# A change to a kernel

A Trainium2 kernel in raw Bass. Each change is traced through the code before it is run; then its result is given, and at the end why.

## The inputs

From the reference program:

~~~python
kernel_name = 'mk_macaron_d1_jaxref_r4_ecbefa'
_drawn_inputs = setup_inputs
def setup_inputs(seed: int=0):
    np.random.seed(seed)
    _w = jnp.asarray
    def _L0_attn_setup():
        import jax, jax.numpy as jnp
        import numpy as np
        EPS = 1.1920929e-07
        def _rms(x):
            return x * jax.lax.rsqrt(jnp.mean(x * x, axis=-1, keepdims=True) + EPS)
        key = jax.random.key(seed)
        k0, k1, k2, k3 = jax.random.split(key, 4)
        B, S, D, DFF = (4, 512, 512, 2048)
        x = jax.random.normal(k0, (B, S, D), dtype=jnp.float32)
        w_qkv = jax.random.normal(k1, (3 * D, D), dtype=jnp.float32) * 0.02
        w_swiglu = jax.random.normal(k2, (2 * DFF, D), dtype=jnp.float32) * 0.02
        w_out = jax.random.normal(k3, (D, DFF), dtype=jnp.float32) * 0.02
        return {'x': x, 'w_qkv': w_qkv, 'w_swiglu': w_swiglu, 'w_out': w_out}
    _L0_attn_in = _L0_attn_setup()
    def _L0_ffn_setup():
        import jax, jax.numpy as jnp
        import numpy as np
        K = 2
        SCALING = 16.0 / 16.0
        key = jax.random.key(seed)
        ks = jax.random.split(key, 7)
        B, T, D, O, E, R = (2, 1024, 512, 512, 8, 16)
        return {'x': jax.random.normal(ks[0], (B, T, D), dtype=jnp.float32), 'W': jax.random.normal(ks[1], (O, D), dtype=jnp.float32) * (1.0 / np.sqrt(D)), 'b': jax.random.normal(ks[2], (O,), dtype=jnp.float32) * 0.02, 'lora_A': jax.random.normal(ks[3], (E, R, D), dtype=jnp.float32) * (1.0 / np.sqrt(D)), 'lora_B': jax.random.normal(ks[4], (E, O, R), dtype=jnp.float32) * 0.02, 'gate_w': jax.random.normal(ks[5], (E, D), dtype=jnp.float32) * 0.02, 'gate_b': jax.random.normal(ks[6], (E,), dtype=jnp.float32) * 0.02}
    _L0_ffn_in = _L0_ffn_setup()
    _d = {'L0_attn_x': _L0_attn_in['x'], 'L0_attn_w_qkv': _L0_attn_in['w_qkv'], 'L0_attn_w_swiglu': _L0_attn_in['w_swiglu'], 'L0_attn_w_out': _L0_attn_in['w_out'], 'L0_ffn_W': _L0_ffn_in['W'], 'L0_ffn_b': _L0_ffn_in['b'], 'L0_ffn_lora_A': _L0_ffn_in['lora_A'], 'L0_ffn_lora_B': _L0_ffn_in['lora_B'], 'L0_ffn_gate_w': _L0_ffn_in['gate_w'], 'L0_ffn_gate_b': _L0_ffn_in['gate_b']}
    _x0 = _d['L0_attn_x']
    _d['L0_attn_x'] = jax.random.normal(jax.random.fold_in(jax.random.key(seed), 1), (4, 1024, 512), dtype=_x0.dtype)
    del _x0
    return _d
def setup_inputs(seed=0):
    import zlib
    import numpy as np
    out = dict(_drawn_inputs(seed))
    spreads = {}
    factors = {'L0_attn_w_qkv': 8.0,
     'L0_attn_w_swiglu': 8.0,
     'L0_attn_w_out': 8.0,
     'L0_ffn_b': 4.645,
     'L0_ffn_gate_b': 23.551}
    for name, (base, spread) in spreads.items():
        noise = np.random.default_rng([zlib.crc32(name.encode()), seed]).standard_normal(out[name].shape)
        drawn = base * np.exp(spread * noise) if base else spread * noise
        out[name] = jnp.asarray(drawn.astype(out[name].dtype))
    for name, factor in factors.items():
        out[name] = (out[name] * factor).astype(out[name].dtype)
    return out
~~~

## The kernel

This version passes the check below. Parts that the changes do not touch are left out, as marked.

~~~python
from contextlib import ExitStack
import numpy as np
import concourse.bass as bass
from concourse import mybir
from concourse.alu_op_type import AluOpType as ALU
F32 = mybir.dt.float32
F32R = mybir.dt.float32r
U32 = mybir.dt.uint32
ACT = mybir.ActivationFunctionType
P = 128
D = 512
KT = D // P
E, R = 8, 16
ER = E * R
AG = ER + E
DFF = 2048
NF = DFF // P
TOKENS = 4096
SEQ = 1024
CHUNK = 512
TPC = CHUNK // P
NCH = TOKENS // CHUNK
CPS = SEQ // CHUNK
LN_EPS = 1e-5
RMS_EPS = 1.1920929e-07
SUM_EPS = 1e-6
O_AG = 0
O_B = O_AG + KT * AG
O_W = O_B + D
O_K = O_W + KT * D
O_V = O_K + KT * D
O_Q = O_V + KT * D
RES = O_Q + KT * D
PIECES = 8
PIECE = RES // PIECES
assert PIECE * PIECES == RES and PIECES % 2 == 0
REC = 2 * D + D
PART = 512
SLOTS = {
    0: ["T1"], 2: ["AG1"], 3: ["SK", "LN3"], 4: ["TG1"], 5: ["T3"], 6: ["WB1"], 7: ["AG3"], 8: ["T2"],
    9: ["TG3"], 10: ["K"], 11: ["V"], 12: ["Q"], 13: ["TW", "LN1"], 14: ["TWV", "TE"], 15: ["WB3", "Y"],
}
STAGE1 = ("SK", "LN1", "T1", "AG1", "TG1", "WB1", "T2", "K", "V", "Q", "TW", "TWV", "TE", "Y")
STAGE3 = ("LN3", "T3", "AG3", "TG3", "WB3")
def chunk_items(with1, with3, first=False):
    for f in range(NF):
        t = f // TPC
        if f == 0:
            main = [[] if first else ["out_a"], [] if first else ["out_b"], ["gate"], ["up"]]
        elif f == 1 and first:
            main = [["gate"], ["out_a"], ["up"], ["out_b"]]
        else:
            main = [["gate"], ["out_a"], ["up"], ["out_b"]]
        for q in range(4):
            for name in main[q]:
                yield name, f, t
            if q < 3:
                yield f"split{q}", f, t
            for name in SLOTS.get(4 * (f % TPC) + q, ()):
                if (name in STAGE1 and with1) or (name in STAGE3 and with3) or (name == "SK" and t == 0):
                    yield name, f, t
def build_program(nc, x, resident, stream, half_bias, gate_bias, consts, out):
    with ExitStack() as ctx:
        def sb(name, shape, dt=F32):
            return ctx.enter_context(nc.sbuf_tensor(name, shape, dt))
        def bank(name):
            return ctx.enter_context(nc.psum_tensor(name, [P, 512], F32))
        def sem(name):
            return ctx.enter_context(nc.semaphore(name))
        res_hi, res_lo = sb("res_hi", [P, RES], F32R), sb("res_lo", [P, RES], F32R)
        raw = [sb(f"raw{i}", [P, REC]) for i in range(2)]
# ... lines 72 to 78 left out
        x0 = [sb(f"x0_{i}", [P, D]) for i in range(2)]
        x1 = sb("x1", [P, D])
# ... lines 81 to 83 left out
        w_tok, wv_tok, eq_tok = sb("w_tok", [P, D]), sb("wv_tok", [P, D]), sb("eq_tok", [P, D])
        cum_w, cum_wv, yf = sb("cum_w", [P, D]), sb("cum_wv", [P, D]), sb("yf", [P, D])
        carry_w, carry_wv = sb("carry_w", [P, KT]), sb("carry_wv", [P, KT])
# ... lines 87 to 89 left out
        norm = {k: sb(f"norm{k}", [P, D]) for k in (1, 2, 3)}
        xt_hi = {k: sb(f"xt_hi{k}", [P, D], F32R) for k in (1, 2, 3)}
        xt_lo = {k: sb(f"xt_lo{k}", [P, D], F32R) for k in (1, 2, 3)}
        bn6 = {k: sb(f"bn6_{k}", [P, 6]) for k in (1, 2, 3)}
        mv = {k: sb(f"mv{k}", [P, 2]) for k in (1, 2, 3)}
        ve = {k: sb(f"ve{k}", [P, 2]) for k in (1, 2, 3)}
        rs = {k: sb(f"rs{k}", [P, 2]) for k in (1, 2, 3)}
# ... lines 97 to 107 left out
        gt_hi = {k: sb(f"gt_hi{k}", [P, P], F32R) for k in (1, 3)}
        gt_lo = {k: sb(f"gt_lo{k}", [P, P], F32R) for k in (1, 3)}
# ... lines 110 to 113 left out
        bank_g, bank_u = bank("bank_g"), bank("bank_u")
        bank_o = [bank(f"bank_o{t}") for t in range(TPC)]
        bank_x = [bank("bank_x0"), bank("bank_x1")]
        BANK = {"T1": 0, "AG1": 0, "TG1": 0, "WB1": 0, "T2": 0, "K": 0, "V": 1, "Q": 0, "TW": 1,
                "TWV": 0, "TE": 1, "T3": 1, "AG3": 1, "TG3": 1, "WB3": 1}
        S = {}
        for name in (
            "const_loaded", "bias_ready", "const_ready", "res_hi_ready", "res_lo_ready",
# ... lines 122 to 136 left out
        raw_loaded = [sem("raw0_loaded"), sem("raw1_loaded")]
        x_loaded = [sem("x0_loaded"), sem("x1_loaded")]
        out_stored = [sem(f"out_stored{t}") for t in range(TPC)]
        def after(eng, name, count):
            if not (isinstance(count, int) and count <= 0):
                eng.wait_ge(S[name], count)
        def apart(eng):
            eng.nop(nofuse=True)
# ... lines 145 to 152 left out
            def end(self):
                assert self.done == self.per, (self.done, self.per)
        def f32(ap):
            return ap.bitcast(F32)
        def sp_load_record(sp, f, ring):
            sp.dma_start(raw[ring][:, :], stream[f % NF]).then_inc(raw_loaded[ring], 16)
        def sp_item(sp, name, f, t, c, last):
            j, m = c + 1, 4 * (c - 1) + t
            if name == "gate" and not (last and f == NF - 1):
                after(sp, "rec_hi_ready", 3 * (NF * c + f + 1))
                after(sp, "rec_lo_ready", 3 * (NF * c + f + 1))
                sp_load_record(sp, f + 2, f % 2)
            elif name == "T1":
                sp_load_x(sp, 4 * j + t, t)
            elif name == "WB3":
                sp_store(sp, m, t, (c - 1) if isinstance(c, int) else None, PAR[0])
        def sp_load_x(sp, n, t):
            after(sp, "x1_ready", n)
            sp.dma_start(x0[(t + 1) % 2][:, :], x[bass.ds((n + 1) * P, P), :]).then_inc(x_loaded[(t + 1) % 2], 16)
        PAR = [0]
# ... lines 173 to 190 left out
        def res_need(end):
            return -(-end // PIECE)
        def pe_item(pe, name, f, t, c, par):
# ... lines 194 to 221 left out
                               rec_hi[ring][:, 2 * D:REC], rec_lo[ring][:, 2 * D:REC], f == 1, f == 0)
                last.then_inc(S["out_done"], 1)
            elif name in STAGE1:
                pe_stage1(pe, name, n, m)
            elif name in STAGE3:
                pe_stage3(pe, name, n, m)
        def pe_stage1(pe, name, n, m):
            if name not in BANK:
                return
            b = bank_x[BANK[name]]
            if name == "T1":
                after(pe, "cumwv_ready", n)
                after(pe, "norm1", n + 1)
                pe_transpose4(pe, b, norm[1]).then_inc(S["t1_done"], 1)
            elif name == "AG1":
# ... lines 237 to 251 left out
            elif name == "K":
                pe.wait_ge(S["res_lo_ready"], res_need(O_V))
                after(pe, "xt_lo2", n + 1)
                pe_from_x(pe, 2, b[:, :], O_K, D).then_inc(S["k_done"], 1)
            elif name == "V":
                pe.wait_ge(S["res_lo_ready"], res_need(O_Q))
                after(pe, "den_ready", n)
# ... lines 259 to 274 left out
        def pe_stage3(pe, name, n, m):
            if name not in BANK:
                return
            b = bank_x[BANK[name]]
            den = n if not isinstance(n, int) else min(n, TPC * NCH)
            if name == "T3":
                after(pe, "den_ready", den)
                after(pe, "x3_ready", m)
                after(pe, "norm3", m + 1)
                pe_transpose4(pe, b, norm[3]).then_inc(S["t3_done"], 1)
            elif name == "AG3":
                after(pe, "xt_lo3", m + 1)
                pe_from_x(pe, 3, b[:, 0:AG], O_AG, AG).then_inc(S["ag3_done"], 1)
            elif name == "TG3":
                after(pe, "gated3", m + 1)
                pe.transpose(b[:, 0:P], gated[3][:, :], ident).then_inc(S["tg3_done"], 1)
            elif name == "WB3":
                if not (isinstance(n, int) and n >= TPC * NCH):
                    after(pe, "den_ready", n + 1)
                after(pe, "gt_lo3", m + 1)
                pe_from_x(pe, 3, b[:, :], O_W, D, stop=False)
                mm3(pe, b[:, :], gt_hi[3][:, :], gt_lo[3][:, :], res_hi[:, O_B:O_W], res_lo[:, O_B:O_W],
                    False, True).then_inc(S["wb3_done"], 1)
        def act_item(act, name, f, t, c, par):
# ... lines 299 to 301 left out
                after(act, "g_done", F + 1)
                after(act, "hlo_ready", F)
                act.activation(hid[:, :], bank_g[:, :], ACT.Tanh, scale=0.5).then_inc(S["tanh_ready"], 1)
            elif name == "up":
                after(act, "h_ready", F + 1)
                after(act, "out_done", 2 * (F - 1))
                act.activation(h_hi[ring][:, :], hid[:, :], ACT.Copy).then_inc(S["hhi_ready"], 1)
            elif name.startswith("split"):
                split_hi(act, int(name[-1]), 1 - ring, f + 1, F + 1, c)
            elif name in STAGE1:
                act_stage1(act, name, n, t, c, 1 - par)
            elif name in STAGE3:
                act_ffn(act, name, 3, m)
        def split_wait_ring(eng, part, F):
            if part == 0:
                after(eng, "g_done", F - 1)
            elif part == 1:
                after(eng, "u_done", F - 1)
            else:
                after(eng, "out_done", 2 * (F - 2))
        def raw_count(f, c):
            return 16 * (PIECES // 2 + NF // 2 * c + f // 2 + 1)
        def split_hi(act, part, ring, f, F, c):
            cols = slice(part * PART, (part + 1) * PART)
            if part == 0:
                act.wait_ge(raw_loaded[ring], raw_count(f, c))
            split_wait_ring(act, part, F)
            act.activation(rec_hi[ring][:, cols], raw[ring][:, cols], ACT.Copy).then_inc(S["rec_hi_ready"], 1)
        def act_ffn(act, name, k, n):
            if name == f"T{k}":
                after(act, f"t{k}_done", n + 1)
                after(act, f"wb{k}_done", n)
                act.activation(xt_hi[k][:, :], bank_x[BANK[name]][:, :], ACT.Copy).then_inc(S[f"xt_hi{k}"], 1)
            elif name == f"AG{k}":
                after(act, f"top{k}", n + 1)
                act.activation(ex[k][:, :], top[k][:, 0:1], ACT.Exp, bias=top[k][:, 1:2],
                               scale=-1.0).then_inc(S[f"ex{k}"], 1)
            elif name == f"TG{k}":
                after(act, f"tg{k}_done", n + 1)
                act.activation(gt_hi[k][:, :], bank_x[BANK[name]][:, 0:P], ACT.Copy).then_inc(S[f"gt_hi{k}"], 1)
        def act_stage1(act, name, n, t, c, par):
            act_ffn(act, name, 1, n)
            if name == "T2":
                after(act, "t2_done", n + 1)
                after(act, "q_done", n)
                act.activation(xt_hi[2][:, :], bank_x[0][:, :], ACT.Copy).then_inc(S["xt_hi2"], 1)
            elif name in ("K", "Q"):
                k = name.lower()
                dst, gone, ready, sign = ((w_tok, "tw_done", "w_ready", 1) if k == "k" else
                                          (eq_tok, "te_done", "eq_ready", -1))
                after(act, f"{k}_done", n + 1)
                after(act, gone, n)
                act.activation(dst[:, :], bank_x[BANK[name]][:, :], ACT.Square,
                               accum_out=qk_sum[k][:, :]).then_inc(S[f"{k}_sum"], 1)
                after(act, f"{k}_scale", n + 1)
                act.activation(dst[:, :], bank_x[BANK[name]][:, :], ACT.Exp,
                               scale=(qk_r["k"] if sign > 0 else q_neg)[:, 0:1]).then_inc(S[ready], 1)
            elif name == "Y":
                after(act, "yf_ready", n + 1)
                after(act, "u_done", NF * c)
                act.activation(y_hi[par][:, :, t * P:(t + 1) * P], yf[:, :].rearrange("p (k m) -> p k m", k=KT),
                               ACT.Copy).then_inc(S["yhi_ready"], 1)
        def dve_item(dve, name, f, t, c, par):
            n, m, F = 4 * (c + 1) + t, 4 * (c - 1) + t, NF * c + f
            ring = f % 2
            if name == "gate":
                after(dve, "tanh_ready", F + 1)
                o = Order(dve, "h_order", 1, F)
                o(dve.scalar_tensor_tensor(out=hid[:, :], in0=hid[:, :], scalar=1.0, in1=bank_g[:, :],
                                           op0=ALU.add, op1=ALU.mult))
                o.end()
            elif name == "up":
                after(dve, "u_done", F + 1)
                dve.tensor_tensor(hid[:, :], hid[:, :], bank_u[:, :], ALU.mult).then_inc(S["h_ready"], 1)
                after(dve, "hhi_ready", F + 1)
                dve.tensor_tensor(h_lo[ring][:, :], hid[:, :], f32(h_hi[ring][:, :]),
                                  ALU.subtract).then_inc(S["hlo_ready"], 1)
            elif name in ("out_a", "out_b"):
# ... lines 380 to 386 left out
            elif name.startswith("split"):
                split_lo(dve, int(name[-1]), 1 - ring, F + 1)
            elif name in STAGE1:
                dve_stage1(dve, name, n, t, c, 1 - par)
            elif name in STAGE3:
                dve_stage3(dve, name, m, t, 1 - par)
        def split_lo(dve, part, ring, F):
            cols = slice(part * PART, (part + 1) * PART)
            after(dve, "rec_hi_ready", 3 * F + part + 1)
            split_wait_ring(dve, part, F)
            dve.tensor_tensor(rec_lo[ring][:, cols], raw[ring][:, cols], f32(rec_hi[ring][:, cols]),
                              ALU.subtract).then_inc(S["rec_lo_ready"], 1)
        def dve_ffn(dve, name, k, n):
            if name == f"T{k}":
                after(dve, f"xt_hi{k}", n + 1)
                dve.tensor_tensor(xt_lo[k][:, :], bank_x[BANK[name]][:, :], f32(xt_hi[k][:, :]),
                                  ALU.subtract).then_inc(S[f"xt_lo{k}"], 1)
            elif name == f"AG{k}":
                b = bank_x[BANK[name]]
                o = Order(dve, f"gate{k}_order", 8, n)
                after(dve, f"ag{k}_done", n + 1)
                o(dve.tensor_tensor(lg[k][:, :], b[:, ER:AG], gbias[:, :], ALU.add))
# ... lines 409 to 427 left out
                                  ALU.mult).then_inc(S[f"gated{k}"], 1)
            elif name == f"TG{k}":
                after(dve, f"gt_hi{k}", n + 1)
                dve.tensor_tensor(gt_lo[k][:, :], bank_x[BANK[name]][:, 0:P], f32(gt_hi[k][:, :]),
                                  ALU.subtract).then_inc(S[f"gt_lo{k}"], 1)
        def dve_ln1(dve, n, t):
            o = Order(dve, "ln1_order", 1, n)
            dve.wait_ge(x_loaded[t % 2], XCOUNT(n, t))
            o(dve.bn_stats(bn6[1][:, :], x0[t % 2][:, :]))
            apart(dve)
            dve.bn_aggr(mv[1][:, :], bn6[1][:, :]).then_inc(S["stats1"], 1)
            after(dve, "rstd1", n + 1)
            after(dve, "t1_done", n)
            dve.tensor_scalar(norm[1][:, :], x0[t % 2][:, :], mv[1][:, 0:1], rs[1][:, 0:1],
                              ALU.subtract, ALU.mult).then_inc(S["norm1"], 1)
        def XCOUNT(n, t):
            return 8 * (n - t % 2) + 16
        def dve_stage1(dve, name, n, t, c, par):
            j = c + 1
            if name == "LN1":
                dve_ln1(dve, n + 1, (t + 1) % TPC)
            dve_ffn(dve, name, 1, n)
            if name == "WB1":
                o = Order(dve, "ln2_order", 1, n)
                after(dve, "wb1_done", n + 1)
                after(dve, "resid1", n + 1)
                dve.scalar_tensor_tensor(out=x1[:, :], in0=bank_x[0][:, :], scalar=0.5, in1=x0[t % 2][:, :],
                                         op0=ALU.mult, op1=ALU.add).then_inc(S["x1_ready"], 1)
                after(dve, "x1_ready", n + 1)
                o(dve.bn_stats(bn6[2][:, :], x1[:, :]))
                apart(dve)
                dve.bn_aggr(mv[2][:, :], bn6[2][:, :]).then_inc(S["stats2"], 1)
                after(dve, "rstd2", n + 1)
                after(dve, "t2_done", n)
                dve.tensor_scalar(norm[2][:, :], x1[:, :], mv[2][:, 0:1], rs[2][:, 1:2],
                                  ALU.subtract, ALU.mult).then_inc(S["norm2"], 1)
                o.end()
            elif name == "SK":
                chunk, par_s, t_s = (j, par, t - 1) if t else (c, 1 - par, TPC - 1)
                if not (isinstance(chunk, int) and chunk < 2):
                    dve.wait_ge(out_stored[t_s], 16 * (chunk - 1))
                dve.tensor_scalar(skip[par_s][t_s][:, :], x1[:, :], skip_ab[:, 0:1], skip_ab[:, 1:2],
                                  ALU.mult, ALU.subtract).then_inc(S["skip_ready"], 1)
            elif name == "T2":
                after(dve, "xt_hi2", n + 1)
                dve.tensor_tensor(xt_lo[2][:, :], bank_x[0][:, :], f32(xt_hi[2][:, :]),
                                  ALU.subtract).then_inc(S["xt_lo2"], 1)
            elif name == "V":
                after(dve, "v_done", n + 1)
                after(dve, "w_ready", n + 1)
                after(dve, "twv_done", n)
                dve.tensor_tensor(wv_tok[:, :], w_tok[:, :], bank_x[1][:, :], ALU.mult).then_inc(S["wv_ready"], 1)
            elif name == "TW":
                after(dve, "tw_done", n + 1)
                dve_scan(dve, n, 0, cum_w, carry_w, bank_x[1], SUM_EPS, t == 0 and par % CPS == 0, "cumw_ready")
            elif name == "TE":
                after(dve, "te_done", n + 1)
                o = Order(dve, "y_order", 1, n)
                dve.scalar_tensor_tensor(out=yf[:, :], in0=bank_x[1][:, :], scalar=1.0, in1=cum_w[:, :],
                                         op0=ALU.add, op1=ALU.mult).then_inc(S["den_ready"], 1)
                after(dve, "den_ready", n + 1)
                o(dve.reciprocal(yf[:, :], yf[:, :]))
                after(dve, "twv_done", n + 1)
                dve_scan(dve, n, 1, cum_wv, carry_wv, bank_x[0], 0.0, t == 0 and par % CPS == 0, "cumwv_ready")
                dve.tensor_tensor(yf[:, :], yf[:, :], cum_wv[:, :], ALU.mult).then_inc(S["yf_ready"], 1)
                o.end()
            elif name == "Y":
# ... lines 495 to 497 left out
        def dve_scan(dve, n, which, cum, carry, b, start, fresh, ready):
            for kt in range(KT):
                cols = slice(kt * P, (kt + 1) * P)
                last = dve.tensor_tensor_scan(cum[:, cols], ones, b[:, cols],
                                              start if fresh else carry[:, kt:kt + 1], ALU.mult, ALU.add)
            last.then_inc(S[ready], 1)
            dve.wait_ge(S[ready], n + 1)
            dve.tensor_copy(carry[:, :].unsqueeze(2),
                            cum[:, :].rearrange("p (k m) -> p k m", k=KT)[:, :, P - 1:P]).then_inc(S["sum_order"], 1)
            dve.wait_ge(S["sum_order"], 2 * n + which + 1)
        def dve_stage3(dve, name, m, t, par):
            sk = skip[par][t]
            if name == "LN3":
                o = Order(dve, "ln3_order", 1, m)
                after(dve, "x2_ready", m + 1)
                o(dve.bn_stats(bn6[3][:, :], sk[:, :]))
                apart(dve)
                dve.bn_aggr(mv[3][:, :], bn6[3][:, :]).then_inc(S["stats3"], 1)
                after(dve, "rstd3", m + 1)
                after(dve, "t3_done", m)
                dve.tensor_scalar(norm[3][:, :], sk[:, :], mv[3][:, 0:1], rs[3][:, 0:1],
                                  ALU.subtract, ALU.mult).then_inc(S["norm3"], 1)
            dve_ffn(dve, name, 3, m)
            if name == "WB3":
                after(dve, "wb3_done", m + 1)
                after(dve, "resid3", m + 1)
                dve.scalar_tensor_tensor(out=sk[:, :], in0=bank_x[1][:, :], scalar=0.5, in1=sk[:, :],
                                         op0=ALU.mult, op1=ALU.add).then_inc(S["x3_ready"], 1)
        def pool_item(pool, name, f, t, c, par):
            n, m = 4 * (c + 1) + t, 4 * (c - 1) + t
            if name in STAGE1:
                pool_stage1(pool, name, n, t)
            elif name == "LN3":
                pool_rstd(pool, 3, m)
            elif name == "T3":
                after(pool, "norm3", m + 1)
                sk = skip[1 - par][t]
                pool.tensor_tensor(sk[:, :], sk[:, :], bias_raw[:, :], ALU.add).then_inc(S["resid3"], 1)
        def pool_rstd(pool, k, n):
            o = Order(pool, f"pool{k}_order", 1, n)
            after(pool, f"stats{k}", n + 1)
            apart(pool)
            o(pool.tensor_scalar(ve[k][:, 0:1], mv[k][:, 1:2], LN_EPS, 1.0, ALU.add, ALU.mult))
            pool.tensor_tensor(rs[k][:, 0:1], ve[k][:, 0:1], minus_half[:, 0:1], ALU.pow).then_inc(S[f"rstd{k}"], 1)
        def pool_stage1(pool, name, n, t):
            if name == "LN1":
                pool_rstd(pool, 1, n + 1)
            elif name == "T1":
                after(pool, "norm1", n + 1)
# ... lines 547 to 559 left out
                pool.tensor_tensor(skip_ab[:, 1:2], rs[2][:, 0:1], mv[2][:, 0:1], ALU.mult).then_inc(S["rstd2"], 1)
# ... lines 561 to 574 left out
                        .then_inc(S["q_scale"], 1)
                o.end()
        def whole(eng, item, fori):
            for t in range(TPC):
                if t:
                    item(eng, "SK", -1, t, -1, 1)
                for name in ("T1", "AG1", "TG1", "WB1", "T2", "K", "V", "Q", "TW", "TWV", "TE", "Y", "LN1"):
                    item(eng, name, -1, t, -1, 1)
            if item is act_item or item is dve_item:
                for part in range(3):
                    item(eng, f"split{part}", -1, TPC - 1, 0, 1)
# ... lines 586 to 595 left out
            for name in ("out_a", "out_b"):
                item(eng, name, 0, 0, NCH, 0)
            for t in range(TPC):
                for name in ("LN3", "T3", "AG3", "TG3", "WB3"):
                    item(eng, name, 0, t, NCH, 0)
        block = ctx.enter_context(nc.Block())
        @block.sync
        def _(sp):
            def item(sp, name, f, t, c, par):
                PAR[0] = 1 - par
                sp_item(sp, name, f, t, c, isinstance(c, int) and c == NCH - 1)
            sp.dma_start(x0[0][:, :], x[0:P, :]).then_inc(x_loaded[0], 16)
            sp.dma_start(const[:, :], consts).then_inc(S["const_loaded"], 16)
            sp.dma_start(bias_raw[:, :], half_bias).then_inc(S["const_loaded"], 16)
            sp.dma_start(gbias[:, :], gate_bias).then_inc(S["const_loaded"], 16)
            for i in range(PIECES):
                after(sp, "res_hi_ready", i - 1)
                after(sp, "res_lo_ready", i - 1)
                sp.dma_start(raw[i % 2][:, 0:PIECE], resident[i]).then_inc(raw_loaded[i % 2], 16)
            for i in range(2):
                after(sp, "res_hi_ready", PIECES - 1 + i)
                after(sp, "res_lo_ready", PIECES - 1 + i)
                sp_load_record(sp, i, i)
            whole(sp, item, sp.Fori)
            for t in range(TPC):
                sp.wait_ge(out_stored[t], 16 * NCH)
        @block.gpsimd
        def _(pool):
            pool.memset(minus_half[:, :], -0.5).then_inc(S["const_ready"], 1)
            pool.wait_ge(S["const_ready"], 1)
            pool.wait_ge(S["bias_ready"], 1)
            pool_rstd(pool, 1, 0)
            whole(pool, pool_item, pool.Fori)
        @block.scalar
        def _(act):
            for i in range(PIECES):
                cols = slice(i * PIECE, (i + 1) * PIECE)
                act.wait_ge(raw_loaded[i % 2], 16 * (i // 2 + 1))
                act.activation(res_hi[:, cols], raw[i % 2][:, 0:PIECE], ACT.Copy).then_inc(S["res_hi_ready"], 1)
            whole(act, act_item, act.Fori)
        @block.vector
        def _(dve):
            dve.wait_ge(S["const_loaded"], 48)
            dve.tensor_scalar(bias_raw[:, :], bias_raw[:, :], 0.5, None, ALU.mult).then_inc(S["bias_ready"], 1)
            dve_ln1(dve, 0, 0)
            for i in range(PIECES):
                cols = slice(i * PIECE, (i + 1) * PIECE)
                after(dve, "res_hi_ready", i + 1)
                dve.tensor_tensor(res_lo[:, cols], raw[i % 2][:, 0:PIECE], f32(res_hi[:, cols]),
                                  ALU.subtract).then_inc(S["res_lo_ready"], 1)
            whole(dve, dve_item, dve.Fori)
        @block.tensor
        def _(pe):
            pe.wait_ge(S["const_loaded"], 48)
            whole(pe, pe_item, pe.Fori)
def kernel(L0_attn_x, L0_attn_w_qkv, L0_attn_w_swiglu, L0_attn_w_out, L0_ffn_W, L0_ffn_b, L0_ffn_lora_A,
# ... lines 652 to 665 left out
    up, gate = arr(L0_attn_w_swiglu)[:DFF], arr(L0_attn_w_swiglu)[DFF:]
# ... lines 667 to 670 left out
    arrays = {
# ... lines 672 to 676 left out
        "consts": np.concatenate([np.eye(P, dtype=np.float32), np.ones((P, P), np.float32),
                                  np.tile(np.arange(E, dtype=np.float32), (P, 1))], 1),
    }
    nc = bacc.Bacc("TRN2", target_bir_lowering=False, num_devices=1, dynamic_dma_scratch_size=8192)
    args = [nc.dram_tensor(name, a.shape, F32, kind="ExternalInput").ap() for name, a in arrays.items()]
    out = nc.dram_tensor("out_rows", (TOKENS, D), F32, kind="ExternalOutput").ap()
# ... lines 683 to 686 left out
~~~

## The check

Each version is built for the chip and then run in the instruction-level simulator with its race detector on. The run must end, and the outputs must be finite and agree with the reference within bounds. A version can fail by a data race, a semaphore race, a deadlock, NaN or inf, wrong values, a read of memory that it has not written, or a refusal by the build. The simulator fills memory that was never written with NaN and refuses most reads of bytes that still belong to an earlier tile.

## Change 1, to the kernel above

~~~diff
--- before.py
+++ after.py
@@ -37,28 +37,32 @@
 REC = 2 * D + D
 PART = 512
 SLOTS = {
-    0: ["T1"], 2: ["AG1"], 3: ["SK", "LN3"], 4: ["TG1"], 5: ["T3"], 6: ["WB1"], 7: ["AG3"], 8: ["T2"],
-    9: ["TG3"], 10: ["K"], 11: ["V"], 12: ["Q"], 13: ["TW", "LN1"], 14: ["TWV", "TE"], 15: ["WB3", "Y"],
+    0: ["T1"], 2: ["AG1"], 3: ["SK", "LN3a"], 4: ["TG1", "LN3b"], 5: ["T3"], 6: ["WB1"], 7: ["LN2b", "AG3"],
+    8: ["T2"], 9: ["TG3"], 10: ["K"], 11: ["V"], 12: ["Q"], 13: ["TW", "LN1a"], 14: ["TWV", "TE"],
+    15: ["LN1b", "Y", "WB3"],
 }
-STAGE1 = ("SK", "LN1", "T1", "AG1", "TG1", "WB1", "T2", "K", "V", "Q", "TW", "TWV", "TE", "Y")
-STAGE3 = ("LN3", "T3", "AG3", "TG3", "WB3")
+STAGE1 = ("SK", "LN1a", "LN1b", "T1", "AG1", "TG1", "WB1", "LN2b", "T2", "K", "V", "Q", "TW", "TWV", "TE",
+          "RA", "RB", "Y")
+STAGE3 = ("LN3a", "LN3b", "T3", "AG3", "TG3", "WB3")
 def chunk_items(with1, with3, first=False):
+    def slot(f, q):
+        for name in SLOTS.get(4 * (f % TPC) + q, ()):
+            if (name in STAGE1 and with1) or (name in STAGE3 and with3) or (name == "SK" and f == 0):
+                yield name
     for f in range(NF):
-        t = f // TPC
         if f == 0:
-            main = [[] if first else ["out_a"], [] if first else ["out_b"], ["gate"], ["up"]]
-        elif f == 1 and first:
-            main = [["gate"], ["out_a"], ["up"], ["out_b"]]
+            order = ([] if first else ["out_a"]) + [*slot(f, 0)] + ([] if first else ["out_b"]) + [*slot(f, 1)]
+            order += ["split0", "gate", *slot(f, 2), "act_gate", "split1", "up", *slot(f, 3),
+                      "act_up", "split2", "low"]
         else:
-            main = [["gate"], ["out_a"], ["up"], ["out_b"]]
-        for q in range(4):
-            for name in main[q]:
-                yield name, f, t
-            if q < 3:
-                yield f"split{q}", f, t
-            for name in SLOTS.get(4 * (f % TPC) + q, ()):
-                if (name in STAGE1 and with1) or (name in STAGE3 and with3) or (name == "SK" and t == 0):
-                    yield name, f, t
+            order = ["gate", "act_gate", *slot(f, 0), "split0", "out_a", *slot(f, 1), "split1", "up", *slot(f, 2)]
+            if f % TPC == TPC - 1 and with1:
+                order += ["act_up", "RA", "low", "RB", "split2"]
+            else:
+                order += ["act_up", "split2", "low"]
+            order += ["out_b", *slot(f, 3)]
+        for name in order:
+            yield name, f, f // TPC
 def build_program(nc, x, resident, stream, half_bias, gate_bias, consts, out):
     with ExitStack() as ctx:
         def sb(name, shape, dt=F32):
@@ -114,8 +118,13 @@
         bank_g, bank_u = bank("bank_g"), bank("bank_u")
         bank_o = [bank(f"bank_o{t}") for t in range(TPC)]
         bank_x = [bank("bank_x0"), bank("bank_x1")]
-        BANK = {"T1": 0, "AG1": 0, "TG1": 0, "WB1": 0, "T2": 0, "K": 0, "V": 1, "Q": 0, "TW": 1,
-                "TWV": 0, "TE": 1, "T3": 1, "AG3": 1, "TG3": 1, "WB3": 1}
+        x0_, x1_ = bank_x
+        BANK = {"T1": x0_, "AG1": x0_, "TG1": x0_, "WB1": x0_, "T2": x0_, "K": x0_, "V": x1_, "Q": x0_,
+                "TW": x1_, "TWV": x0_, "TE": x1_, "T3": x1_, "AG3": x1_, "TG3": x1_, "WB3": x1_}
+        EARLY = dict(BANK, T1=bank_o[0], AG1=bank_o[1], TG1=bank_o[2], WB1=bank_o[3], T2=bank_g, K=bank_u,
+                     TW=bank_g, TWV=bank_u)
+        def side_bank(name, f):
+            return (EARLY if f < 0 else BANK)[name]
         S = {}
         for name in (
             "const_loaded", "bias_ready", "const_ready", "res_hi_ready", "res_lo_ready",
@@ -162,7 +171,7 @@
                 after(sp, "rec_hi_ready", 3 * (NF * c + f + 1))
                 after(sp, "rec_lo_ready", 3 * (NF * c + f + 1))
                 sp_load_record(sp, f + 2, f % 2)
-            elif name == "T1":
+            elif name == "T1" and not (f < 0 and t == 0):
                 sp_load_x(sp, 4 * j + t, t)
             elif name == "WB3":
                 sp_store(sp, m, t, (c - 1) if isinstance(c, int) else None, PAR[0])
@@ -222,13 +231,13 @@
                                rec_hi[ring][:, 2 * D:REC], rec_lo[ring][:, 2 * D:REC], f == 1, f == 0)
                 last.then_inc(S["out_done"], 1)
             elif name in STAGE1:
-                pe_stage1(pe, name, n, m)
+                pe_stage1(pe, name, n, m, f)
             elif name in STAGE3:
                 pe_stage3(pe, name, n, m)
-        def pe_stage1(pe, name, n, m):
+        def pe_stage1(pe, name, n, m, f):
             if name not in BANK:
                 return
-            b = bank_x[BANK[name]]
+            b = side_bank(name, f)
             if name == "T1":
                 after(pe, "cumwv_ready", n)
                 after(pe, "norm1", n + 1)
@@ -252,6 +261,7 @@
             elif name == "K":
                 pe.wait_ge(S["res_lo_ready"], res_need(O_V))
                 after(pe, "xt_lo2", n + 1)
+                after(pe, "cumwv_ready", n)
                 pe_from_x(pe, 2, b[:, :], O_K, D).then_inc(S["k_done"], 1)
             elif name == "V":
                 pe.wait_ge(S["res_lo_ready"], res_need(O_Q))
@@ -275,7 +285,7 @@
         def pe_stage3(pe, name, n, m):
             if name not in BANK:
                 return
-            b = bank_x[BANK[name]]
+            b = BANK[name]
             den = n if not isinstance(n, int) else min(n, TPC * NCH)
             if name == "T3":
                 after(pe, "den_ready", den)
@@ -302,16 +312,21 @@
                 after(act, "g_done", F + 1)
                 after(act, "hlo_ready", F)
                 act.activation(hid[:, :], bank_g[:, :], ACT.Tanh, scale=0.5).then_inc(S["tanh_ready"], 1)
-            elif name == "up":
+            elif name == "act_up":
                 after(act, "h_ready", F + 1)
                 after(act, "out_done", 2 * (F - 1))
                 act.activation(h_hi[ring][:, :], hid[:, :], ACT.Copy).then_inc(S["hhi_ready"], 1)
             elif name.startswith("split"):
                 split_hi(act, int(name[-1]), 1 - ring, f + 1, F + 1, c)
             elif name in STAGE1:
-                act_stage1(act, name, n, t, c, 1 - par)
+                act_stage1(act, name, n, t, c, 1 - par, f)
             elif name in STAGE3:
-                act_ffn(act, name, 3, m)
+                act_ffn(act, name, 3, m, f)
+            elif name.startswith("res"):
+                i = int(name[3:])
+                cols = slice(i * PIECE, (i + 1) * PIECE)
+                act.wait_ge(raw_loaded[i % 2], 16 * (i // 2 + 1))
+                act.activation(res_hi[:, cols], raw[i % 2][:, 0:PIECE], ACT.Copy).then_inc(S["res_hi_ready"], 1)
         def split_wait_ring(eng, part, F):
             if part == 0:
                 after(eng, "g_done", F - 1)
@@ -327,34 +342,34 @@
                 act.wait_ge(raw_loaded[ring], raw_count(f, c))
             split_wait_ring(act, part, F)
             act.activation(rec_hi[ring][:, cols], raw[ring][:, cols], ACT.Copy).then_inc(S["rec_hi_ready"], 1)
-        def act_ffn(act, name, k, n):
+        def act_ffn(act, name, k, n, f):
             if name == f"T{k}":
                 after(act, f"t{k}_done", n + 1)
                 after(act, f"wb{k}_done", n)
-                act.activation(xt_hi[k][:, :], bank_x[BANK[name]][:, :], ACT.Copy).then_inc(S[f"xt_hi{k}"], 1)
+                act.activation(xt_hi[k][:, :], side_bank(name, f)[:, :], ACT.Copy).then_inc(S[f"xt_hi{k}"], 1)
             elif name == f"AG{k}":
                 after(act, f"top{k}", n + 1)
                 act.activation(ex[k][:, :], top[k][:, 0:1], ACT.Exp, bias=top[k][:, 1:2],
                                scale=-1.0).then_inc(S[f"ex{k}"], 1)
             elif name == f"TG{k}":
                 after(act, f"tg{k}_done", n + 1)
-                act.activation(gt_hi[k][:, :], bank_x[BANK[name]][:, 0:P], ACT.Copy).then_inc(S[f"gt_hi{k}"], 1)
-        def act_stage1(act, name, n, t, c, par):
-            act_ffn(act, name, 1, n)
+                act.activation(gt_hi[k][:, :], side_bank(name, f)[:, 0:P], ACT.Copy).then_inc(S[f"gt_hi{k}"], 1)
+        def act_stage1(act, name, n, t, c, par, f):
+            act_ffn(act, name, 1, n, f)
             if name == "T2":
                 after(act, "t2_done", n + 1)
                 after(act, "q_done", n)
-                act.activation(xt_hi[2][:, :], bank_x[0][:, :], ACT.Copy).then_inc(S["xt_hi2"], 1)
+                act.activation(xt_hi[2][:, :], side_bank(name, f)[:, :], ACT.Copy).then_inc(S["xt_hi2"], 1)
             elif name in ("K", "Q"):
                 k = name.lower()
                 dst, gone, ready, sign = ((w_tok, "tw_done", "w_ready", 1) if k == "k" else
                                           (eq_tok, "te_done", "eq_ready", -1))
                 after(act, f"{k}_done", n + 1)
                 after(act, gone, n)
-                act.activation(dst[:, :], bank_x[BANK[name]][:, :], ACT.Square,
+                act.activation(dst[:, :], side_bank(name, f)[:, :], ACT.Square,
                                accum_out=qk_sum[k][:, :]).then_inc(S[f"{k}_sum"], 1)
                 after(act, f"{k}_scale", n + 1)
-                act.activation(dst[:, :], bank_x[BANK[name]][:, :], ACT.Exp,
+                act.activation(dst[:, :], side_bank(name, f)[:, :], ACT.Exp,
                                scale=(qk_r["k"] if sign > 0 else q_neg)[:, 0:1]).then_inc(S[ready], 1)
             elif name == "Y":
                 after(act, "yf_ready", n + 1)
@@ -364,15 +379,16 @@
         def dve_item(dve, name, f, t, c, par):
             n, m, F = 4 * (c + 1) + t, 4 * (c - 1) + t, NF * c + f
             ring = f % 2
-            if name == "gate":
+            if name == "act_gate":
                 after(dve, "tanh_ready", F + 1)
                 o = Order(dve, "h_order", 1, F)
                 o(dve.scalar_tensor_tensor(out=hid[:, :], in0=hid[:, :], scalar=1.0, in1=bank_g[:, :],
                                            op0=ALU.add, op1=ALU.mult))
                 o.end()
-            elif name == "up":
+            elif name == "act_up":
                 after(dve, "u_done", F + 1)
                 dve.tensor_tensor(hid[:, :], hid[:, :], bank_u[:, :], ALU.mult).then_inc(S["h_ready"], 1)
+            elif name == "low":
                 after(dve, "hhi_ready", F + 1)
                 dve.tensor_tensor(h_lo[ring][:, :], hid[:, :], f32(h_hi[ring][:, :]),
                                   ALU.subtract).then_inc(S["hlo_ready"], 1)
@@ -387,22 +403,28 @@
             elif name.startswith("split"):
                 split_lo(dve, int(name[-1]), 1 - ring, F + 1)
             elif name in STAGE1:
-                dve_stage1(dve, name, n, t, c, 1 - par)
+                dve_stage1(dve, name, n, t, c, 1 - par, f)
             elif name in STAGE3:
-                dve_stage3(dve, name, m, t, 1 - par)
+                dve_stage3(dve, name, m, t, 1 - par, f)
+            elif name.startswith("res"):
+                i = int(name[3:])
+                cols = slice(i * PIECE, (i + 1) * PIECE)
+                after(dve, "res_hi_ready", i + 1)
+                dve.tensor_tensor(res_lo[:, cols], raw[i % 2][:, 0:PIECE], f32(res_hi[:, cols]),
+                                  ALU.subtract).then_inc(S["res_lo_ready"], 1)
         def split_lo(dve, part, ring, F):
             cols = slice(part * PART, (part + 1) * PART)
             after(dve, "rec_hi_ready", 3 * F + part + 1)
             split_wait_ring(dve, part, F)
             dve.tensor_tensor(rec_lo[ring][:, cols], raw[ring][:, cols], f32(rec_hi[ring][:, cols]),
                               ALU.subtract).then_inc(S["rec_lo_ready"], 1)
-        def dve_ffn(dve, name, k, n):
+        def dve_ffn(dve, name, k, n, f):
             if name == f"T{k}":
                 after(dve, f"xt_hi{k}", n + 1)
-                dve.tensor_tensor(xt_lo[k][:, :], bank_x[BANK[name]][:, :], f32(xt_hi[k][:, :]),
+                dve.tensor_tensor(xt_lo[k][:, :], side_bank(name, f)[:, :], f32(xt_hi[k][:, :]),
                                   ALU.subtract).then_inc(S[f"xt_lo{k}"], 1)
             elif name == f"AG{k}":
-                b = bank_x[BANK[name]]
+                b = side_bank(name, f)
                 o = Order(dve, f"gate{k}_order", 8, n)
                 after(dve, f"ag{k}_done", n + 1)
                 o(dve.tensor_tensor(lg[k][:, :], b[:, ER:AG], gbias[:, :], ALU.add))
@@ -428,40 +450,39 @@
                                   ALU.mult).then_inc(S[f"gated{k}"], 1)
             elif name == f"TG{k}":
                 after(dve, f"gt_hi{k}", n + 1)
-                dve.tensor_tensor(gt_lo[k][:, :], bank_x[BANK[name]][:, 0:P], f32(gt_hi[k][:, :]),
+                dve.tensor_tensor(gt_lo[k][:, :], side_bank(name, f)[:, 0:P], f32(gt_hi[k][:, :]),
                                   ALU.subtract).then_inc(S[f"gt_lo{k}"], 1)
-        def dve_ln1(dve, n, t):
-            o = Order(dve, "ln1_order", 1, n)
-            dve.wait_ge(x_loaded[t % 2], XCOUNT(n, t))
-            o(dve.bn_stats(bn6[1][:, :], x0[t % 2][:, :]))
+        def dve_stats(dve, k, n, src):
+            o = Order(dve, f"ln{k}_order", 1, n)
+            o(dve.bn_stats(bn6[k][:, :], src))
             apart(dve)
-            dve.bn_aggr(mv[1][:, :], bn6[1][:, :]).then_inc(S["stats1"], 1)
-            after(dve, "rstd1", n + 1)
-            after(dve, "t1_done", n)
-            dve.tensor_scalar(norm[1][:, :], x0[t % 2][:, :], mv[1][:, 0:1], rs[1][:, 0:1],
-                              ALU.subtract, ALU.mult).then_inc(S["norm1"], 1)
+            dve.bn_aggr(mv[k][:, :], bn6[k][:, :]).then_inc(S[f"stats{k}"], 1)
+        def dve_norm(dve, k, n, src):
+            after(dve, f"rstd{k}", n + 1)
+            after(dve, f"t{k}_done", n)
+            col = 1 if k == 2 else 0
+            dve.tensor_scalar(norm[k][:, :], src, mv[k][:, 0:1], rs[k][:, col:col + 1],
+                              ALU.subtract, ALU.mult).then_inc(S[f"norm{k}"], 1)
         def XCOUNT(n, t):
             return 8 * (n - t % 2) + 16
-        def dve_stage1(dve, name, n, t, c, par):
+        def dve_stage1(dve, name, n, t, c, par, f):
             j = c + 1
-            if name == "LN1":
-                dve_ln1(dve, n + 1, (t + 1) % TPC)
-            dve_ffn(dve, name, 1, n)
+            x_next = x0[(t + 1) % 2][:, :]
+            dve_ffn(dve, name, 1, n, f)
+            if name == "LN1a":
+                dve.wait_ge(x_loaded[(t + 1) % 2], XCOUNT(n + 1, t + 1))
+                dve_stats(dve, 1, n + 1, x_next)
+            elif name == "LN1b":
+                dve_norm(dve, 1, n + 1, x_next)
             if name == "WB1":
-                o = Order(dve, "ln2_order", 1, n)
                 after(dve, "wb1_done", n + 1)
                 after(dve, "resid1", n + 1)
-                dve.scalar_tensor_tensor(out=x1[:, :], in0=bank_x[0][:, :], scalar=0.5, in1=x0[t % 2][:, :],
+                dve.scalar_tensor_tensor(out=x1[:, :], in0=side_bank(name, f)[:, :], scalar=0.5, in1=x0[t % 2][:, :],
                                          op0=ALU.mult, op1=ALU.add).then_inc(S["x1_ready"], 1)
                 after(dve, "x1_ready", n + 1)
-                o(dve.bn_stats(bn6[2][:, :], x1[:, :]))
-                apart(dve)
-                dve.bn_aggr(mv[2][:, :], bn6[2][:, :]).then_inc(S["stats2"], 1)
-                after(dve, "rstd2", n + 1)
-                after(dve, "t2_done", n)
-                dve.tensor_scalar(norm[2][:, :], x1[:, :], mv[2][:, 0:1], rs[2][:, 1:2],
-                                  ALU.subtract, ALU.mult).then_inc(S["norm2"], 1)
-                o.end()
+                dve_stats(dve, 2, n, x1[:, :])
+            elif name == "LN2b":
+                dve_norm(dve, 2, n, x1[:, :])
             elif name == "SK":
                 chunk, par_s, t_s = (j, par, t - 1) if t else (c, 1 - par, TPC - 1)
                 if not (isinstance(chunk, int) and chunk < 2):
@@ -470,25 +491,28 @@
                                   ALU.mult, ALU.subtract).then_inc(S["skip_ready"], 1)
             elif name == "T2":
                 after(dve, "xt_hi2", n + 1)
-                dve.tensor_tensor(xt_lo[2][:, :], bank_x[0][:, :], f32(xt_hi[2][:, :]),
+                dve.tensor_tensor(xt_lo[2][:, :], side_bank(name, f)[:, :], f32(xt_hi[2][:, :]),
                                   ALU.subtract).then_inc(S["xt_lo2"], 1)
             elif name == "V":
                 after(dve, "v_done", n + 1)
                 after(dve, "w_ready", n + 1)
                 after(dve, "twv_done", n)
-                dve.tensor_tensor(wv_tok[:, :], w_tok[:, :], bank_x[1][:, :], ALU.mult).then_inc(S["wv_ready"], 1)
+                dve.tensor_tensor(wv_tok[:, :], w_tok[:, :], side_bank(name, f)[:, :], ALU.mult).then_inc(S["wv_ready"], 1)
             elif name == "TW":
                 after(dve, "tw_done", n + 1)
-                dve_scan(dve, n, 0, cum_w, carry_w, bank_x[1], SUM_EPS, t == 0 and par % CPS == 0, "cumw_ready")
+                dve_scan(dve, n, 0, cum_w, carry_w, side_bank(name, f), SUM_EPS, t == 0 and par % CPS == 0, "cumw_ready")
             elif name == "TE":
                 after(dve, "te_done", n + 1)
+                dve.scalar_tensor_tensor(out=yf[:, :], in0=side_bank(name, f)[:, :], scalar=1.0, in1=cum_w[:, :],
+                                         op0=ALU.add, op1=ALU.mult).then_inc(S["den_ready"], 1)
+            elif name == "RA":
+                after(dve, "den_ready", n + 1)
+                dve.reciprocal(yf[:, 0:D // 2], yf[:, 0:D // 2])
+            elif name == "RB":
                 o = Order(dve, "y_order", 1, n)
-                dve.scalar_tensor_tensor(out=yf[:, :], in0=bank_x[1][:, :], scalar=1.0, in1=cum_w[:, :],
-                                         op0=ALU.add, op1=ALU.mult).then_inc(S["den_ready"], 1)
-                after(dve, "den_ready", n + 1)
-                o(dve.reciprocal(yf[:, :], yf[:, :]))
-                after(dve, "twv_done", n + 1)
-                dve_scan(dve, n, 1, cum_wv, carry_wv, bank_x[0], 0.0, t == 0 and par % CPS == 0, "cumwv_ready")
+                o(dve.reciprocal(yf[:, D // 2:D], yf[:, D // 2:D]))
+                dve_scan(dve, n, 1, cum_wv, carry_wv, side_bank("TWV", f), 0.0, t == 0 and par % CPS == 0,
+                         "cumwv_ready")
                 dve.tensor_tensor(yf[:, :], yf[:, :], cum_wv[:, :], ALU.mult).then_inc(S["yf_ready"], 1)
                 o.end()
             elif name == "Y":
@@ -505,29 +529,24 @@
             dve.tensor_copy(carry[:, :].unsqueeze(2),
                             cum[:, :].rearrange("p (k m) -> p k m", k=KT)[:, :, P - 1:P]).then_inc(S["sum_order"], 1)
             dve.wait_ge(S["sum_order"], 2 * n + which + 1)
-        def dve_stage3(dve, name, m, t, par):
+        def dve_stage3(dve, name, m, t, par, f):
             sk = skip[par][t]
-            if name == "LN3":
-                o = Order(dve, "ln3_order", 1, m)
+            if name == "LN3a":
                 after(dve, "x2_ready", m + 1)
-                o(dve.bn_stats(bn6[3][:, :], sk[:, :]))
-                apart(dve)
-                dve.bn_aggr(mv[3][:, :], bn6[3][:, :]).then_inc(S["stats3"], 1)
-                after(dve, "rstd3", m + 1)
-                after(dve, "t3_done", m)
-                dve.tensor_scalar(norm[3][:, :], sk[:, :], mv[3][:, 0:1], rs[3][:, 0:1],
-                                  ALU.subtract, ALU.mult).then_inc(S["norm3"], 1)
-            dve_ffn(dve, name, 3, m)
+                dve_stats(dve, 3, m, sk[:, :])
+            elif name == "LN3b":
+                dve_norm(dve, 3, m, sk[:, :])
+            dve_ffn(dve, name, 3, m, f)
             if name == "WB3":
                 after(dve, "wb3_done", m + 1)
                 after(dve, "resid3", m + 1)
-                dve.scalar_tensor_tensor(out=sk[:, :], in0=bank_x[1][:, :], scalar=0.5, in1=sk[:, :],
+                dve.scalar_tensor_tensor(out=sk[:, :], in0=BANK[name][:, :], scalar=0.5, in1=sk[:, :],
                                          op0=ALU.mult, op1=ALU.add).then_inc(S["x3_ready"], 1)
         def pool_item(pool, name, f, t, c, par):
             n, m = 4 * (c + 1) + t, 4 * (c - 1) + t
             if name in STAGE1:
                 pool_stage1(pool, name, n, t)
-            elif name == "LN3":
+            elif name == "LN3a":
                 pool_rstd(pool, 3, m)
             elif name == "T3":
                 after(pool, "norm3", m + 1)
@@ -540,7 +559,7 @@
             o(pool.tensor_scalar(ve[k][:, 0:1], mv[k][:, 1:2], LN_EPS, 1.0, ALU.add, ALU.mult))
             pool.tensor_tensor(rs[k][:, 0:1], ve[k][:, 0:1], minus_half[:, 0:1], ALU.pow).then_inc(S[f"rstd{k}"], 1)
         def pool_stage1(pool, name, n, t):
-            if name == "LN1":
+            if name == "LN1a":
                 pool_rstd(pool, 1, n + 1)
             elif name == "T1":
                 after(pool, "norm1", n + 1)
@@ -575,11 +594,15 @@
                         .then_inc(S["q_scale"], 1)
                 o.end()
         def whole(eng, item, fori):
+            for name in ("res0", "T1", "res1", "AG1", "LN1a", "res2", "TG1", "LN1b", "res3", "WB1", "res4",
+                         "LN2b", "res5", "res6", "res7"):
+                item(eng, name, -1, 0, -1, 1)
             for t in range(TPC):
-                if t:
-                    item(eng, "SK", -1, t, -1, 1)
-                for name in ("T1", "AG1", "TG1", "WB1", "T2", "K", "V", "Q", "TW", "TWV", "TE", "Y", "LN1"):
-                    item(eng, name, -1, t, -1, 1)
+                for name, ahead in (("T2", 0), ("SK", 1), ("T1", 1), ("K", 0), ("AG1", 1), ("LN1a", 1), ("V", 0),
+                                    ("Q", 0), ("TG1", 1), ("LN1b", 1), ("TW", 0), ("WB1", 1), ("TWV", 0),
+                                    ("TE", 0), ("LN2b", 1), ("RA", 0), ("RB", 0), ("Y", 0)):
+                    if t + ahead < TPC:
+                        item(eng, name, -1, t + ahead, -1, 1)
             if item is act_item or item is dve_item:
                 for part in range(3):
                     item(eng, f"split{part}", -1, TPC - 1, 0, 1)
@@ -596,7 +619,7 @@
             for name in ("out_a", "out_b"):
                 item(eng, name, 0, 0, NCH, 0)
             for t in range(TPC):
-                for name in ("LN3", "T3", "AG3", "TG3", "WB3"):
+                for name in ("LN3a", "LN3b", "T3", "AG3", "TG3", "WB3"):
                     item(eng, name, 0, t, NCH, 0)
         block = ctx.enter_context(nc.Block())
         @block.sync
@@ -608,6 +631,7 @@
             sp.dma_start(const[:, :], consts).then_inc(S["const_loaded"], 16)
             sp.dma_start(bias_raw[:, :], half_bias).then_inc(S["const_loaded"], 16)
             sp.dma_start(gbias[:, :], gate_bias).then_inc(S["const_loaded"], 16)
+            sp_load_x(sp, 0, 0)
             for i in range(PIECES):
                 after(sp, "res_hi_ready", i - 1)
                 after(sp, "res_lo_ready", i - 1)
@@ -628,21 +652,14 @@
             whole(pool, pool_item, pool.Fori)
         @block.scalar
         def _(act):
-            for i in range(PIECES):
-                cols = slice(i * PIECE, (i + 1) * PIECE)
-                act.wait_ge(raw_loaded[i % 2], 16 * (i // 2 + 1))
-                act.activation(res_hi[:, cols], raw[i % 2][:, 0:PIECE], ACT.Copy).then_inc(S["res_hi_ready"], 1)
             whole(act, act_item, act.Fori)
         @block.vector
         def _(dve):
             dve.wait_ge(S["const_loaded"], 48)
             dve.tensor_scalar(bias_raw[:, :], bias_raw[:, :], 0.5, None, ALU.mult).then_inc(S["bias_ready"], 1)
-            dve_ln1(dve, 0, 0)
-            for i in range(PIECES):
-                cols = slice(i * PIECE, (i + 1) * PIECE)
-                after(dve, "res_hi_ready", i + 1)
-                dve.tensor_tensor(res_lo[:, cols], raw[i % 2][:, 0:PIECE], f32(res_hi[:, cols]),
-                                  ALU.subtract).then_inc(S["res_lo_ready"], 1)
+            dve.wait_ge(x_loaded[0], 16)
+            dve_stats(dve, 1, 0, x0[0][:, :])
+            dve_norm(dve, 1, 0, x0[0][:, :])
             whole(dve, dve_item, dve.Fori)
         @block.tensor
         def _(pe):
~~~

### Trace

1. Hunks in order.
- `SLOTS`, `STAGE1`, `STAGE3`, `chunk_items`: LN1, LN2 and LN3 are cut into halves, the reciprocal becomes `RA` and `RB`, and `act_gate`, `act_up`, `low` are new item names.
- `BANK` now holds tensors; `EARLY` redirects f < 0 work to `bank_o[0..3]`, `bank_g`, `bank_u`; `side_bank` chooses.
- `sp_item`: T1 at f < 0, t = 0 no longer loads x.
- `pe_stage1`: takes f; K gains `after(pe, "cumwv_ready", n)`. `pe_stage3` uses `BANK[name]`.
- `act_item`, `act_ffn`, `act_stage1`: "up" becomes "act_up", `res` items are added, banks come through `side_bank`.
- `dve_item`, `dve_ffn`: the same renames, "low" split off, `res` items.
- `dve_stats` and `dve_norm` replace `dve_ln1`; LN2b, LN1a, LN1b.
- `dve_stage1`: TE reduced; RA and RB hold reciprocals and the second scan; the `twv_done` n+1 wait goes.
- `dve_stage3`, `pool_item`, `pool_stage1`: LN3a, LN3b, LN1a names.
- `whole`: new prologue with a leading t = 0 block and an `ahead` list; the epilogue gets LN3a and LN3b.
- Sync, scalar and vector blocks: `sp_load_x(sp, 0, 0)` early; the `res` loops move into `whole`.

2. New names on each queue. ACT Tanh stays at "gate", as its lines are context of the hunk. DVE's `after(dve, "tanh_ready", F + 1)` sits at "act_gate", later in every order list. ACT's Copy at "act_up" waits `h_ready` F+1, which DVE increments at its own "act_up"; DVE's "low" then waits `hhi_ready`. The chain is acyclic. The head of `pe_item` is partly left out, so its treatment of unknown names is not judged.

3. Resident pieces. O_B = 4·136 = 544, O_W = 1056, O_K = 3104, RES = 9248, PIECE = 1156. AG1 needs one piece, and `res0` precedes it. WB1 reads up to O_K, three pieces; `res0` to `res2` precede it, and `res3` too. SP issues piece i after both halves of piece i−2 are split. The leading block does not stall on pieces.

4. Does x tile 1 arrive exactly once? `sp_load_x(sp, 0, 0)` has count 0 in its `x1_ready` wait, loads rows 128 to 255 into `x0[1]`, and increments `x_loaded[1]` to 16. T1 at t = 0 is skipped by `not (f < 0 and t == 0)`. LN1a of t = 0 waits XCOUNT(1, 1) = 8·(1−1)+16 = 16. The counts match.

5. Leading block, t = 0, n = 4·(−1+1)+0 = 0. T1: `after(pe, "cumwv_ready", 0)` is skipped by `count <= 0`, and `norm1` ≥ 1 is met by the vector block's `dve_norm(dve, 1, 0, ...)`. The transpose goes to `bank_o[0]`; ACT and DVE read it there through `side_bank`. LN1a writes stats for n = 1; LN1b waits `rstd1` 2, from Pool's LN1a, and `t1_done` 1. WB1 makes `x1_ready` 1 and stats2; LN2b waits `rstd2` 1. The block can finish.

6. RB without its `twv_done` wait: can the scan read TWV too early? DVE waited `te_done` n+1 in TE, and PE issues TWV before TE. The Trainium skill's TensorE page states that matmuls complete in program order, so `te_done` covers the TWV bank. This closes.

7. RA's reciprocal has no increment; is its half of `yf` ordered before the last multiply? `o(dve.reciprocal(yf[:, D // 2:D], ...))` follows it on the same engine under `y_order`, and the second scan increments `cumwv_ready`, which `dve.wait_ge(S[ready], n + 1)` waits for. The VectorE queue is strict FIFO, as the Trainium skill's PSUM page says, and RA precedes instructions whose completion is awaited. The body of `Order.__call__` is left out, but the scan's own printed wait serves as well.

8. Now the new loop, first trip t = 0. The items are, in every engine's order: T2 of 0, SK of 1, T1 of 1, K of 0, AG1 of 1, LN1a of 1, V of 0, Q of 0, TG1 of 1, LN1b of 1, and later TW 0, WB1 1, TWV 0, TE 0, LN2b 1, RA 0, RB 0, Y 0. Question: can PE issue T1 of tile 1 at that place? The item is `item(eng, "T1", -1, 1, -1, 1)`. The line defining n in `pe_item` is left out, but the printed DVE line gives n = 4·(c+1)+t = 1, and PE's `after(pe, "norm1", n + 1)` pairs with it tile for tile. With n = 1, the unchanged first wait in PE's T1 is `after(pe, "cumwv_ready", n)`, that is `cumwv_ready` ≥ 1. It is not skipped, since 1 is not ≤ 0.

9. Who raises `cumwv_ready` to 1? The printed increment is `last.then_inc(S[ready], 1)` in `dve_scan`, with "cumwv_ready" passed only in RB. The first one is RB of n = 0, sixteen places into the list (RB is second last), after T1 of 1. On DVE, TE of 0 comes before RB of 0 and waits `te_done` 1. PE raises `te_done` in TE of 0, which lies after T1 of 1 on the PE queue. PE is therefore waiting for an event that needs a later PE instruction.

10. Is there an escape through another engine? DVE itself reaches T1 of 1 and executes `after(dve, "xt_hi1", 2)`. ACT raises that only after `after(act, "t1_done", 2)`, and `t1_done` 2 comes from the very transpose PE has not issued. So ACT and DVE stop at the same item, and Pool and SP stop later on counts that these engines feed. An engine's queue does not pass over a wait. The cycle holds: PE T1(1) → DVE RB(0) → PE TE(0) → PE T1(1).

11. Did the older order meet this wait? The old `whole` ran TE of tile t, with the scan, before T1 of tile t+1, so `cumwv_ready` n was reached first. The wait guarded `bank_x[0]`, shared by TWV and T1. The change moved T1 to `bank_o[0]` for f < 0 and added an equal wait to K, where n = 0 for tile 0 is harmless and n = 1 comes after RB of 0. T1's own line stayed as context in the hunk.

12. Remaining places, briefly. K of tile 1 writes `bank_u`, last read by the TWV scan, and its new wait covers that. T2 of tile 1 in `bank_g` follows DVE's scan of TW of tile 0, but whether T2's left-out waits cover it is not judged. In the steady loop T1 of n sits after RB of n−1 in item order, so the same wait is met there.

13. Weighing. The stall at T1 of tile 1 is certain on every schedule, since it depends only on program order and counts, and it comes in the prologue before any output is stored. Nothing else examined is met earlier. The forecast is that PE, ACT and DVE halt in the first trip of the prologue loop and the run does not end.

Verdict before the run: it deadlocks (chance of passing: 3 in 100).

### Result

The version deadlocked.

~~~text
DeadlockException: Deadlock detected!
simulate(): machine quiescent with 7 timeline(s) still parked — deadlock:
  Core 0: DVE waits for ACT, ACT waits for PE, PE waits for DVE.
  The program has branches, so an instruction said to be still to come may never run.
  Core 0: DVE is stuck at I-4098 (TensorTensor, kernel.py:424): xt_hi1 (Sem119) is 1 and must be >= 2. ACT I-1810 (Activation, kernel.py:349) would add 1, but comes 1 instruction after I-1809, where ACT is stuck; 22 more instructions would add to it.
  Core 0: ACT is stuck at I-1809 (EventSemaphore, just before kernel.py:349): t1_done (Sem116) is 1 and must be >= 2. PE I-9363 (Matmult, kernel.py:191) would add 1, but comes 4 instructions after I-9359, where PE is stuck; 22 more instructions would add to it.
  Core 0: PE is stuck at I-9359 (EventSemaphore, just before kernel.py:191): cumwv_ready (Sem160) is 0 and must be >= 1. DVE I-4165 (TensorScalarPtr, kernel.py:525) would add 1, but comes 42 instructions after I-4098, where DVE is stuck; 23 more instructions would add to it.
  Core 0: SP is stuck at I-86 (DMACopy, kernel.py:180): x1_ready (Sem144) is 1 and must be >= 2. DVE I-4147 (TensorScalarPtr, kernel.py:480) would add 1, but comes 30 instructions after I-4098, where DVE is stuck; 22 more instructions would add to it.
  Core 0: PL is stuck at I-782 (EventSemaphore, just before kernel.py:586): k_sum (Sem147) is 0 and must be >= 1. ACT I-1812 (Activation, kernel.py:369) would add 1, but comes 2 instructions after I-1809, where ACT is stuck; 23 more instructions would add to it.
~~~

## Trying a fix

Steps 8 to 11 found this fault. PE's stop on `cumwv_ready`, 0 where 1 is needed, is T1 of tile 1. ACT's `t1_done` and DVE's `xt_hi1`, each 1 and needing 2, close the cycle. The wait must apply only where T1 writes `bank_x[0]`.

~~~diff
--- before.py
+++ after.py
@@ -240,5 +240,5 @@
             b = side_bank(name, f)
             if name == "T1":
-                after(pe, "cumwv_ready", n)
+                after(pe, "cumwv_ready", n if f >= 0 else 0)
                 after(pe, "norm1", n + 1)
                 pe_transpose4(pe, b, norm[1]).then_inc(S["t1_done"], 1)
~~~

Prologue T1 writes `bank_o[0]`. Its `norm1` wait follows DVE's previous `xt_lo1` subtract, which itself follows ACT's read, so reuse of that bank stays ordered. K keeps its wait for `bank_u`. From f = 0 on, T1 still waits for RB, and the first such T1 precedes gate and up, covering the borrowed banks. The risk is a second fault hidden so far, such as RA's unsignalled write or a left-out wait that does not suit the interleaved prologue. Chance of passing: 80 in 100.

The patched version passed the check.

The run confirms that the cycle is gone and that the hazards the forecast feared do not stop the check; it was not run on a chip. The patch cures the fault and gives up no overlap: T1 of the next tile still runs early in the prologue, and K keeps its own wait for `bank_u`. That the first loop T1 covers the borrowed banks leans on left-out lines of `whole`.

## Why change 1 failed

Each engine keeps its program order and a wait stops everything behind it, so a wait cannot be met by work that needs what stands behind it; the code and the message show this. Before the change, `whole` ran TE of tile t, scan included, before T1 of tile t+1. A chip would hang too: the Trainium skill's page on debugging hangs names unsatisfiable semaphore waits as a cause (not run).

The trace in hindsight. The forecast was right. Steps 8 to 10 decided it, and the message bears them out, though it gives the increment by line and does not name RB. Step 9's "sixteen places into the list" fits only when counted from the first entry: RB is the seventeenth of eighteen, fourteen after T1. Step 8 took n from DVE's printed line because PE's is left out; the message's count confirms it. Steps 2 and 12 left PE's handling of new names and T2's waits open; the patched version leaves both as they are, and the check accepts them.

To carry over. When stages are reordered so that one tile's work runs among another's, check every count wait whose place relative to its increment has moved, unchanged or new, against where that increment now falls in each engine's order.
